# A change to a kernel

A Trainium2 kernel in raw Bass. Each change is traced through the code before it is run; then its result is given, and at the end why.

## The inputs

From the reference program:

~~~python
kernel_name = 'mk_gnn_preln_d4_gnn_r8_104db3'
~~~

The reference program's inputs, by name, type and shape:

~~~text
x: float32 [6250, 128]
src: int32 [106250]
dst: int32 [106250]
edge_weight: float32 [106250]
L0_gnn_Wq: float32 [128, 128]
L0_gnn_bq: float32 [128]
L0_gnn_Wk: float32 [128, 128]
L0_gnn_bk: float32 [128]
L0_gnn_Wv: float32 [128, 128]
L0_gnn_bv: float32 [128]
L0_gnn_Ws: float32 [128, 128]
L0_gnn_bs: float32 [128]
L0_gnn_Wg: float32 [384, 1]
L0_gnn_bg: float32 [1]
L0_gnn_gamma: float32 [128]
L0_gnn_beta: float32 [128]
L0_gnn_alpha: float32 []
L1_gnn_mlp_w1: float32 [256, 64]
L1_gnn_mlp_b1: float32 [64]
L1_gnn_mlp_w2: float32 [64, 1]
L1_gnn_mlp_b2: float32 [1]
L1_gnn_conv_w: float32 [128, 128]
L1_gnn_conv_b: float32 [128]
L2_gnn_W1: float32 [128, 128]
L2_gnn_b1: float32 [128]
L2_gnn_W2: float32 [128, 128]
L2_gnn_b2: float32 [128]
L3_gnn_W: float32 [4, 128, 32]
L3_gnn_a_l: float32 [4, 32, 1]
L3_gnn_a_r: float32 [4, 32, 1]
L3_gnn_bias: float32 [128]
~~~

## The kernel

This version passes the check below. Parts that the changes do not touch are left out, as marked.

~~~python
import concourse.bass as bass
from concourse import mybir
from contextlib import ExitStack
fp32 = mybir.dt.float32
bf16 = mybir.dt.bfloat16
i32 = mybir.dt.int32
ALU = mybir.AluOpType
ACT = mybir.ActivationFunctionType
AX = mybir.AxisListType.X
P = 128
N = 6250
E = 106250
F = 128
H = 4
D = F // H
NB = -(-N // P)
NTAIL = N - (NB - 1) * P
NPAD = NB * P
# ... lines 19 to 23 left out
ROWS = NPAD + P
GB = 7
GROUPS = NB // GB
# ... lines 27 to 30 left out
SCALE = 1.0 / float(D) ** 0.5
assert NB % GB == 0 and T % CH == 0 and BATCHES % 2 == 0
class Chain:
    def __init__(self, eng, sem, start=0):
        self.eng, self.sem, self.start, self.n = eng, sem, start, 0
    def link(self, ins):
        self.n += 1
        ins.then_inc(self.sem, 1)
        self.eng.wait_ge(self.sem, self.start + self.n)
class Phase(ExitStack):
    def __init__(self, nc):
        super().__init__()
        self.nc, self.sems = nc, []
    def __exit__(self, *exc):
        if self.sems and exc[0] is None:
            self.nc.clear_and_free_semaphores(self.sems)
            self.nc.all_engine_barrier()
        return super().__exit__(*exc)
def gnn_kernel(nc, a, out):
    ctx = ExitStack()
    def sb(name, shape, dt=fp32, where=None):
        return (where or ctx).enter_context(nc.sbuf_tensor(name, shape, dt))
    def ps(where, name, shape):
        return where.enter_context(nc.psum_tensor(name, shape, fp32))
    def sem(where, name):
        s = nc.alloc_semaphore(name)
        where.sems.append(s)
        return s
# ... lines 59 to 61 left out
    tab_ax = dram("tab_ax", [ROWS, F // 2 + F])
# ... lines 63 to 68 left out
    with ctx:
        x_nat = sb("x_nat", [P, NB, F])
        keep = sb("keep", [P, NB, F])
        acc = sb("acc", [P, ROWS])
# ... lines 73 to 77 left out
        ident = sb("ident", [P, P])
        dinv = sb("dinv", [P, 2 * NB])
        w_of = {k: sb("w_" + k, [P, n]) for k, n in (("gate", 2 * F), ("gcn", F), ("mid", F), ("gat", F + 2 * H))}
        b_gate = sb("b_gate", [P, 2 * F])
        wgs = sb("wgs", [P, F])
        wgc = sb("wgc", [P, 1])
# ... lines 84 to 86 left out
        row_of = {k: sb("r_" + k, [P, F]) for k in ("gamma", "beta", "gcn", "mid", "gat", "out", "mlp")}
        col = sb("col", [P, 3])
        near, near_stack = {}, {}
# ... lines 90 to 148 left out
                def _(ae):
                    for to, of in loads[:len(loads) // 2 - 1:-1]:
                        ae.dma_start(to, of).then_inc(s_ld, 16)
                    ae.wait_ge(s_zero, 1)
                    for k, name in enumerate(("L3_gnn_a_l", "L3_gnn_a_r")):
                        for h in range(H):
                            ae.dma_start(att[h * D:(h + 1) * D, k * H + h:k * H + h + 1], a[name][h]).then_inc(s_att, 16)
                    for t in tabs:
                        ae.dma_start(t[NPAD:ROWS, :], zero[:, 0:t.shape[1]]).then_inc(s_pad, 16)
# ... lines 158 to 186 left out
                def _(pool):
                    nc.gpsimd.iota(iota[:], [[1, P]], base=0, channel_multiplier=0,
                                   allow_small_or_imprecise_dtypes=True).then_inc(s_io, 1)
                    nc.gpsimd.iota(minus_p[:], [[0, 1]], base=0, channel_multiplier=-1,
                                   allow_small_or_imprecise_dtypes=True)
                    nc.gpsimd.iota(minus_q[:], [[0, 1]], base=-P, channel_multiplier=-1,
                                   allow_small_or_imprecise_dtypes=True)
                    nc.gpsimd.memset(ident[:], 0.0).then_inc(s_io, 1)
                    pool.wait_ge(s_io, 2)
                    nc.gpsimd.affine_select(out=ident[:], in_=ident[:], compare_op=ALU.not_equal, fill=1.0,
                                            base=0, pattern=[[-1, P]], channel_multiplier=1).then_inc(s_io, 1)
# ... lines 198 to 233 left out
                def _(pe):
                    pe.wait_ge(s_ld, 16 * len(loads))
                    pe.wait_ge(s_io, 3)
                    nc.tensor.transpose(pW[:, 0, :], w_of["gat"][:, 0:F], ident[:]).then_inc(s_gatT, 1)
                    pe.wait_ge(s_gatc, 1)
                    pe.wait_ge(s_att, 16 * 2 * H)
                    nc.tensor.matmul(pW[:, 1, 0:2 * H], gatT[:], att[:], start=True, stop=True).then_inc(s_wa, 1)
        def edge_pass():
            RW, WW, v0 = F // 2 + F, F // 2, F // 2
            RB, LB = 4, 3
# ... lines 244 to 305 left out
                    def _(pool):
                        for n in range(BATCHES):
                            b = n % RB
                            if n >= RB:
                                pool.wait_ge(s_pre, n - RB + 1)
                                pool.wait_ge(s_spill[b], 16 * (n // RB))
                            for u in range(TB):
                                t = n * TB + u
                                nc.gpsimd.indirect_dma_start(
                                    rows[:, b, u, :], None, tab_ax,
                                    bass.IndirectOffsetOnAxis(src_idx[:, t:t + 1], 0)).then_inc(s_rows[b], 16)
# ... lines 317 to 440 left out
        def attend(layer):
# ... lines 442 to 445 left out
            G = 4
# ... lines 447 to 449 left out
            R = {0: LAG + 2, 3: LAG + 9}[layer]
            LB = 3
            LOAD = 8
            FAR = 16
            with Phase(nc) as cx:
# ... lines 455 to 480 left out
                pA = ps(cx, L + "pA", [P, 2, G, P])
# ... lines 482 to 519 left out
                with nc.Block() as block:
# ... lines 521 to 541 left out
                    def _(pool):
                        for g in range(NG):
                            if g >= R:
                                pool.wait_ge(s_wrow, g - R + 1)
                            for u in range(G):
                                t = g * G + u
                                nc.gpsimd.indirect_dma_start(
                                    rows[:, g % R, u, :], None, table,
                                    bass.IndirectOffsetOnAxis(src_idx[:, t:t + 1], 0)).then_inc(s_rows[g % R], 16)
# ... lines 551 to 602 left out
                    def _(act_e):
# ... lines 604 to 614 left out
                        def one_hot(g):
                            if g >= 2:
                                act_e.wait_ge(s_sum, g - 1)
                            for u in range(G):
                                t = g * G + u
                                last = nc.scalar.activation(hotA[:, g % 2, u, :], iota[:], ACT.Square, scale=-1.0,
                                                            bias=local[:, t:t + 1])
# ... lines 622 to 640 left out
                    def _(dve):
# ... lines 642 to 730 left out
                        def add(g, u):
                            n = added(g - 1) if g else 1
                            at = ats[g * G % LOAD:g * G % LOAD + G]
# ... lines 734 to 753 left out
                        if layer == 3:
                            of = near["e"][:].rearrange("p (b h) -> p b h", h=H)
# ... lines 756 to 766 left out
                        for s in range(STEPS):
# ... lines 768 to 770 left out
                            if g >= 0 and g * G % LOAD == 0:
                                _, ats = nc.values_load_multi_w_load_instructions(
# ... lines 773 to 794 left out
        def weighted_sums(name):
            with Phase(nc) as cx:
                L = name + "_"
                RB, LB, SB = 3, 4, 3
# ... lines 799 to 810 left out
                pA = ps(cx, L + "pA", [P, SB, TB, P])
# ... lines 812 to 824 left out
                s_scaled = sem(cx, L + "s_scaled")
                with nc.Block() as block:
                    @block.sync
                    def _(sp):
                        def load_line(n):
                            if n >= LB:
                                sp.wait_ge(s_lo, n - LB + 1)
                            sp.dma_start(line[:, n % LB, :], bass.AP(tensor=src_lo.tensor, offset=n * (TB * P),
                                                                     ap=[[0, P], [1, TB * P]])).then_inc(s_line[n % LB], 16)
                        for n in range(LB - 1):
                            load_line(n)
                        for n in range(BATCHES):
                            if n >= RB:
                                sp.wait_ge(s_wrow, n - RB + 1)
                            sp.dma_start(rows[:, n % RB], spill[:, n * TB:(n + 1) * TB, :]).then_inc(s_rows[n % RB], 16)
                            if n + LB - 1 < BATCHES:
                                load_line(n + LB - 1)
                    @block.gpsimd
                    def _(pool):
# ... lines 844 to 858 left out
                    def _(pe):
# ... lines 860 to 887 left out
                    def _(act_e):
                        for n in range(BATCHES):
                            b = n % SB
                            if n >= SB:
                                act_e.wait_ge(s_sum, n - SB + 1)
                            for u in range(TB):
                                t = n * TB + u
                                last = nc.scalar.activation(hot[:, b, u, :], iota[:], ACT.Square, scale=-1.0,
                                                            bias=local[:, t:t + 1])
                            last.then_inc(s_square, 1)
                            act_e.wait_ge(s_square, n + 1)
                            nc.scalar.activation(hot[:, b], hot[:, b], ACT.Relu, scale=-1.0, bias=one[:]
                                                 ).then_inc(s_hot, 1)
                    @block.vector
                    def _(dve):
# ... lines 903 to 943 left out
                        for n in range(BATCHES + 3):
                            if n >= 3:
                                _, at = nc.values_load_multi_w_load_instructions(
# ... lines 947 to 957 left out
        def convolve(name):
            G, HOTS, R, LOAD = 4, 4, 8, 16
# ... lines 960 to 978 left out
            with Phase(nc) as cx:
# ... lines 980 to 983 left out
                turned = sb(L + "turned", [P, G * P], fp32, cx)
# ... lines 985 to 991 left out
                pA = ps(cx, L + "pA", [P, HOTS, G, P])
# ... lines 993 to 1011 left out
                with nc.Block() as block:
                    @block.sync
                    def _(sp):
                        def lines(k):
                            if k >= 1:
                                sp.wait_ge(s_code, k)
                            for to, of in ((lo, src_lo), (hi1, src_hi)):
                                sp.dma_start(to[:], bass.AP(tensor=of.tensor, offset=X0 + k * G * P,
                                                            ap=[[0, P], [1, G * P]])).then_inc(s_lines, 16)
                        lines(0)
                        for k in range(1, XG):
                            lines(k)
                    @block.gpsimd
                    def _(pool):
                        for g in range(NF):
                            if g >= R:
                                pool.wait_ge(s_sum, place["f", g - R] + 1)
                            for u in range(G):
                                t = g * G + u
                                nc.gpsimd.indirect_dma_start(
                                    rows[:, g % R, u, :], None, tab_row,
                                    bass.IndirectOffsetOnAxis(src_idx[:, t:t + 1], 0)).then_inc(s_rows[g % R], 16)
                    @block.scalar
                    def _(ae):
# ... lines 1036 to 1046 left out
                        for i in range(GROUPS):
                            of = keep[:, i * GB:(i + 1) * GB, :]
# ... lines 1049 to 1057 left out
                    def _(pe):
# ... lines 1059 to 1076 left out
                        for q, (kind, g) in enumerate(order):
# ... lines 1078 to 1085 left out
                            if kind == "f":
                                pe.wait_ge(s_rows[g % R], 16 * G * (g // R + 1))
                                of = rows[:, g % R]
                            else:
                                pe.wait_ge(s_x, g + 1)
                                of = rows_x[:, g % 2]
# ... lines 1092 to 1096 left out
                    def _(dve):
# ... lines 1098 to 1118 left out
                        def split(i):
                            of = keep[:, i * GB:(i + 1) * GB, :]
# ... lines 1121 to 1134 left out
                        done = 1
                        for q, (kind, g) in enumerate(order):
# ... lines 1137 to 1139 left out
                            if kind != "f":
                                _, at_x = nc.values_load_multi_w_load_instructions(
                                    base[0:1, t0:t0 + G], engines=[dve.engine], min_val=0, max_val=N,
                                    skip_runtime_bounds_check_because="base holds nodes")
                            elif t0 % LOAD == 0:
                                _, ats = nc.values_load_multi_w_load_instructions(
# ... lines 1146 to 1151 left out
                            for u in range(G):
                                at = ats[(t0 + u) % LOAD] if kind == "f" else at_x[u]
                                dve.wait_ge(s_add, done)
                                nc.vector.tensor_tensor(acc[:, bass.ds(at, P)], acc[:, bass.ds(at, P)],
                                                        pA[:, q % HOTS, u, :], ALU.add).then_inc(s_add, 1)
# ... lines 1157 to 1159 left out
        def node_phase(kind):
# ... lines 1161 to 1165 left out
            SW = {"in": 2 * F, "gate": F // 2 + F, "gat": F + H}.get(kind, 1)
# ... lines 1167 to 1170 left out
            RING = 4
            with Phase(nc) as cx:
                L = kind + "_"
                hb = sb(L + "hb", [P, 2, GB, F], fp32, cx)
                tmp = sb(L + "tmp", [P, GB, F], fp32, cx)
                hT = sb(L + "hT", [P, GB * P], fp32, cx)
                stats = sb(L + "stats", [P, GB, 6], fp32, cx)
                mv = sb(L + "mv", [P, GB, 2], fp32, cx)
                rss = sb(L + "rss", [P, 2, GB], fp32, cx)
                nbs = sb(L + "nbs", [P, 2, GB], fp32, cx)
                spacer = sb(L + "spacer", [P, 1], fp32, cx)
                slab = sb(L + "slab", [P, 2, GB, SW], fp32, cx)
                pA = ps(cx, L + "pA", [P, GB + 1, P])
                pH = ps(cx, L + "pH", [P, 8, P])
                pG = ps(cx, L + "pG", [P, RING, 4 * F])
                s_c = sem(cx, L + "s_c")
                s_sums = sem(cx, L + "s_sums")
                s_read = sem(cx, L + "s_read")
                s_var = sem(cx, L + "s_var")
                s_std = sem(cx, L + "s_std")
                s_nb = sem(cx, L + "s_nb")
                s_h = sem(cx, L + "s_h")
                s_ht = sem(cx, L + "s_ht")
                s_hT = sem(cx, L + "s_hT")
                s_mm = sem(cx, L + "s_mm")
                s_evd = sem(cx, L + "s_evd")
                s_eva = sem(cx, L + "s_eva")
                s_st = [sem(cx, L + f"s_st{b}") for b in range(2)]
                s_x = sem(cx, L + "s_x")
                if kind == "gate":
                    tm2 = sb(L + "tm2", [P, GB, F], fp32, cx)
                    gskip = sb(L + "gskip", [P, 2, GB, F], fp32, cx)
                    zskip = sb(L + "zskip", [P, GB], fp32, cx)
# ... lines 1204 to 1206 left out
                    s_skip = sem(cx, L + "s_skip")
                    s_z = sem(cx, L + "s_z")
                    s_gate = sem(cx, L + "s_gate")
                    s_var1 = sem(cx, L + "s_var1")
                    s_std1 = sem(cx, L + "s_std1")
                    s_nb1 = sem(cx, L + "s_nb1")
                    s_n1 = sem(cx, L + "s_n1")
                    s_scaled = sem(cx, L + "s_scaled")
                    s_affine = sem(cx, L + "s_affine")
                def of_group(v, g):
                    return v[:, g * GB:(g + 1) * GB, :]
                def rows_of(table, g, c0, c1):
                    return of_group(table[0:NPAD, c0:c1].rearrange("(b p) c -> p b c", p=P), g)
# ... lines 1220 to 1222 left out
                with nc.Block() as block:
                    @block.sync
                    def _(sp):
                        for g in range(GROUPS):
                            b = g % 2
                            if kind == "out":
# ... lines 1229 to 1231 left out
                                sp.dma_start(out[g * GB * P:end * P, :].rearrange("(b p) f -> p b f", p=P),
                                             x_nat[:, g * GB:end, :]).then_inc(s_st[b], 16)
                                if last:
                                    sp.dma_start(out[(NB - 1) * P:N, :], x_nat[0:NTAIL, NB - 1, :]
                                                 ).then_inc(s_st[1 - b], 16)
                                continue
                            if by_dve:
                                sp.wait_ge(s_evd, (g + 1) * GB)
                            if by_act:
                                sp.wait_ge(s_eva, (g + 1) * GB)
                            for table, c0, c1, at in stores:
                                of = slab[:, b, :, at:at + c1 - c0] if slabbed else of_group(keep, g)
                                sp.dma_start(rows_of(table, g, c0, c1), of).then_inc(s_st[b], 16)
                        m = max(len(stores), 1)
                        sp.wait_ge(s_st[0], 16 * m * ((GROUPS + 1) // 2))
                        sp.wait_ge(s_st[1], 16 * m * (GROUPS // 2) + (16 if kind == "out" else 0))
                    @block.gpsimd
                    def _(pool):
                        if kind == "gate":
                            def skip_part(g):
                                if g >= 2:
                                    pool.wait_ge(s_z, g - 1)
                                nc.gpsimd.tensor_tensor(gskip[:, g % 2], of_group(keep, g),
                                                        wgs[:].unsqueeze(1).to_broadcast([P, GB, F]), ALU.mult
                                                        ).then_inc(s_skip, 1)
                            def affine(g):
                                for u in range(GB):
                                    pool.wait_ge(s_n1, g * GB + u + 1)
                                    nc.gpsimd.tensor_tensor(tm2[:, u, :], tm2[:, u, :], row_of["gamma"][:], ALU.mult
                                                            ).then_inc(s_scaled, 1)
                                    if u >= 1:
                                        pool.wait_ge(s_scaled, g * GB + u)
                                        nc.gpsimd.tensor_tensor(tm2[:, u - 1, :], tm2[:, u - 1, :], row_of["beta"][:],
                                                                ALU.add)
                                pool.wait_ge(s_scaled, (g + 1) * GB)
                                nc.gpsimd.tensor_tensor(tm2[:, GB - 1, :], tm2[:, GB - 1, :], row_of["beta"][:], ALU.add
                                                        ).then_inc(s_affine, 1)
# ... lines 1269 to 1274 left out
                    def _(pe):
                        def turn_sums(g):
                            if g >= 1:
                                pe.wait_ge(s_read, g)
                            for u in range(GB):
                                at = (g * GB + u) * P
# ... lines 1281 to 1288 left out
                            last.then_inc(s_sums, 1)
                        if sums:
                            turn_sums(0)
                        for g in range(GROUPS):
# ... lines 1293 to 1296 left out
                            pe.wait_ge(s_h, g + 1)
                            if g >= 1:
                                pe.wait_ge(s_hT, g)
                            for u in range(GB):
                                last = nc.tensor.transpose(pH[:, u, :], hb[:, g % 2, u, :], ident[:])
                            last.then_inc(s_ht, 1)
                            pe.wait_ge(s_hT, g + 1)
                            for u in range(GB):
                                n = g * GB + u
                                if n >= RING and by_dve:
                                    pe.wait_ge(s_evd, n - RING + 1)
                                if n >= RING and by_act:
                                    pe.wait_ge(s_eva, n - RING + 1)
                                nc.tensor.matmul(pG[:, n % RING, 0:cols], hT[:, u * P:(u + 1) * P], w_of[kind][:],
                                                 start=True, stop=True).then_inc(s_mm, 1)
                    @block.scalar
                    def _(ae):
                        def normalise(g):
                            rs, nb = rss[:, g % 2], nbs[:, g % 2]
                            ae.wait_ge(s_var, g + 1)
                            nc.scalar.activation(rs, rs, ACT.Sqrt).then_inc(s_std, 1)
                            ae.wait_ge(s_nb, g + 1)
                            if g >= 2:
                                ae.wait_ge(s_ht, g - 1)
                            for u in range(GB):
                                last = nc.scalar.activation(hb[:, g % 2, u, :], x_nat[:, g * GB + u, :], ACT.Relu,
                                                            scale=rs[:, u:u + 1], bias=nb[:, u:u + 1])
                            last.then_inc(s_h, 1)
                        def gate(g):
                            ae.wait_ge(s_z, g + 1)
                            nc.scalar.activation(z[:, 1, :], z[:, 0, :], ACT.Sigmoid, bias=col[:, 1:2]).then_inc(s_gate, 1)
                            ae.wait_ge(s_var1, g + 1)
                            nc.scalar.activation(rs1[:], rs1[:], ACT.Sqrt).then_inc(s_std1, 1)
                            ae.wait_ge(s_nb1, g + 1)
                            for u in range(GB):
                                nc.scalar.activation(tm2[:, u, :], tmp[:, u, :], ACT.Identity, scale=rs1[:, u:u + 1],
                                                     bias=nb1[:, u:u + 1]).then_inc(s_n1, 1)
                        def turned(g):
                            ae.wait_ge(s_ht, g + 1)
                            if g >= 1:
                                ae.wait_ge(s_mm, g * GB)
                            nc.scalar.activation(hT[:, 0:4 * P].rearrange("p (u n) -> p u n", n=P), pH[:, 0:4, :], ACT.Copy)
                            nc.scalar.activation(hT[:, 4 * P:GB * P].rearrange("p (u n) -> p u n", n=P), pH[:, 4:GB, :],
                                                 ACT.Copy).then_inc(s_hT, 1)
                        def evict(g):
                            b = g % 2
                            if slabbed and kind != "gate" and g >= 2:
                                ae.wait_ge(s_st[b], 16 * len(stores) * (g // 2))
                            for u in range(GB):
                                n = g * GB + u
                                p = pG[:, n % RING, :]
                                ae.wait_ge(s_mm, n + 1)
                                if kind == "gate":
                                    ae.wait_ge(s_evd, n + 1)
# ... lines 1351 to 1354 left out
                                else:
                                    last = nc.scalar.activation(keep[:, n, :], p[:, 0:F], ACT.Copy,
                                                                scale=dinv[:, NB + n:NB + n + 1])
                                last.then_inc(s_eva, 1)
# ... lines 1359 to 1372 left out
                    def _(dve):
# ... lines 1374 to 1376 left out
                        def moments(of, rs, nb, var, std, done, g):
# ... lines 1378 to 1380 left out
                            nc.vector.memset(spacer[:], 0.0)
                            for u in range(GB):
                                last = nc.vector.bn_aggr(mv[:, u, :], stats[:, u, :])
                            c.link(last)
                            nc.vector.tensor_scalar(rs, mv[:, :, 1], 1e-5, None, ALU.add).then_inc(var, 1)
                            dve.wait_ge(std, g + 1)
                            c.link(nc.vector.reciprocal(rs, rs))
                            nc.vector.scalar_tensor_tensor(nb, mv[:, :, 0], -1.0, rs, ALU.mult, ALU.mult).then_inc(done, 1)
                        def own_moments(g):
                            moments(of_group(x_nat, g), rss[:, g % 2], nbs[:, g % 2], s_var, s_std, s_nb, g)
                        def mix(g):
                            agg, ki = pA[:, 0:GB, :], of_group(keep, g)
                            dve.wait_ge(s_skip, g + 1)
                            c.link(nc.vector.tensor_reduce(zskip[:], gskip[:, g % 2], AX, ALU.add))
                            dve.wait_ge(s_sums, g + 1)
                            nc.vector.tensor_tensor(z[:, 0, :], pA[:, GB, 0:GB], zskip[:], ALU.add).then_inc(s_z, 1)
                            c.link(nc.vector.tensor_tensor(tm2[:], ki, agg, ALU.subtract))
                            dve.wait_ge(s_gate, g + 1)
                            for u in range(GB):
                                last = nc.vector.scalar_tensor_tensor(tmp[:, u, :], tm2[:, u, :], z[:, 1, u:u + 1],
                                                                      pA[:, u, :], ALU.mult, ALU.add)
                            last.then_inc(s_read, 1)
                            dve.wait_ge(s_read, g + 1)
                            moments(tmp, rs1[:], nb1[:], s_var1, s_std1, s_nb1, g)
                        def join(g):
                            xi = of_group(x_nat, g)
                            dve.wait_ge(s_affine, g + 1)
                            c.link(nc.vector.tensor_scalar(tmp[:], tm2[:], 0.0, col[:, 2:3], ALU.min, ALU.mult))
                            c.link(nc.vector.scalar_tensor_tensor(tmp[:], tm2[:], 0.0, tmp[:], ALU.max, ALU.add))
                            c.link(nc.vector.tensor_tensor(xi, xi, tmp[:], ALU.add))
                            own_moments(g)
                        def combine(g):
                            xi = of_group(x_nat, g)
                            dve.wait_ge(s_sums, g + 1)
                            if kind == "out":
                                nc.vector.tensor_tensor(xi, pA[:, 0:GB, :], over_blocks(row_of["out"][:]), ALU.add
                                                        ).then_inc(s_x, 1)
                                dve.wait_ge(s_x, g + 1)
                                dve.sem_inc(s_read, 1)
                                return
                            to = hb[:, g % 2] if kind == "mid" else tmp[:]
                            if kind == "mid" and g >= 2:
                                dve.wait_ge(s_ht, g - 1)
                            for u in range(GB):
                                n = g * GB + u + (0 if kind == "gcn" else NB)
                                last = nc.vector.scalar_tensor_tensor(to[:, u, :], pA[:, u, :], dinv[:, n:n + 1],
                                                                      row_of[kind][:], ALU.mult, ALU.add)
                            last.then_inc(s_read, 1)
                            dve.wait_ge(s_read, g + 1)
                            if kind == "mid":
                                dve.sem_inc(s_h, 1)
                                return
                            if kind == "gat":
                                c.link(nc.vector.scalar_tensor_tensor(tmp[:], tmp[:], 0.1, tmp[:], ALU.mult, ALU.max))
                            c.link(nc.vector.tensor_tensor(xi, xi, tmp[:], ALU.add))
                            own_moments(g)
                        def evict(g):
                            b = g % 2
                            if g >= 2:
                                dve.wait_ge(s_st[b], 16 * len(stores) * (g // 2))
                            for u in range(GB):
                                n = g * GB + u
                                p = pG[:, n % RING, :]
                                dve.wait_ge(s_mm, n + 1)
                                if kind == "in":
                                    nc.vector.tensor_tensor(slab[:, b, u, :], p[:, 0:2 * F], b_in[:, 0:2 * F], ALU.add)
                                    nc.vector.tensor_tensor(close[:, n * NW:(n + 1) * NW], p[:, 2 * F:3 * F],
                                                            b_in[:, 2 * F:3 * F], ALU.add)
                                    last = nc.vector.tensor_tensor(keep[:, n, :], p[:, 3 * F:4 * F], b_in[:, 3 * F:4 * F],
                                                                   ALU.add)
                                else:
                                    nc.vector.tensor_tensor(slab[:, b, u, :], p[:, 0:SW], b_gate[:, 0:SW], ALU.add)
                                    last = nc.vector.tensor_tensor(close[:, n * NW:(n + 1) * NW], p[:, SW:SW + NW],
                                                                   b_gate[:, SW:SW + NW], ALU.add)
                                last.then_inc(s_evd, 1)
                        if NW:
                            nc.vector.memset(close[:, NB * NW:(NB + 1) * NW], 0.0)
                        if kind == "gate":
                            mix(0)
                            join(0)
                            for g in range(GROUPS):
                                if g + 1 < GROUPS:
                                    mix(g + 1)
                                evict(g)
                                if g + 1 < GROUPS:
                                    join(g + 1)
                        elif kind == "in":
                            own_moments(0)
                            for g in range(GROUPS):
                                if g + 1 < GROUPS:
                                    own_moments(g + 1)
                                evict(g)
# ... lines 1473 to 1478 stand in the diff
        near_stack["k"].close()
        middle = ctx.enter_context(ExitStack())
# ... lines 1481 to 1487 stand in the diff
        middle.close()
        node_phase("gcn")
        convolve("sum2")
        node_phase("mid")
        convolve("sum3")
        near["e"] = sb("near_e", [P, (NB + 1) * H])
        node_phase("gat")
        attend(3)
        node_phase("out")
_WEIGHTS = ['L0_gnn_Wq', 'L0_gnn_bq', 'L0_gnn_Wk', 'L0_gnn_bk', 'L0_gnn_Wv', 'L0_gnn_bv', 'L0_gnn_Ws', 'L0_gnn_bs',
            'L0_gnn_Wg', 'L0_gnn_bg', 'L0_gnn_gamma', 'L0_gnn_beta', 'L0_gnn_alpha', 'L1_gnn_mlp_w1', 'L1_gnn_mlp_b1',
            'L1_gnn_mlp_w2', 'L1_gnn_mlp_b2', 'L1_gnn_conv_w', 'L1_gnn_conv_b', 'L2_gnn_W1', 'L2_gnn_b1', 'L2_gnn_W2',
            'L2_gnn_b2', 'L3_gnn_W', 'L3_gnn_a_l', 'L3_gnn_a_r', 'L3_gnn_bias']
def kernel(**inputs):
    import numpy as _np
    import concourse.bacc as _bacc
    from concourse import mybir as _mybir
    from concourse.bass_utils import run_bass_kernel_spmd as _run
    def by_tile(v, fill):
        line = _np.full(EP, fill, v.dtype)
        line[:E] = v
        return _np.ascontiguousarray(line.reshape(T, P).T)
    src, dst = _np.asarray(inputs["src"]), _np.asarray(inputs["dst"])
    line = _np.full((1, EP + 2), N, dst.dtype)
    line[0, 0] = line[0, -1] = -1
    line[0, 1:1 + E] = dst
    src_pt = by_tile(src, 0)
    arrays = {"x": _np.ascontiguousarray(inputs["x"]), "src_pt": src_pt, "dst_pt": by_tile(dst, N),
              "src_run": _np.ascontiguousarray(src_pt.T).reshape(P, T),
              "dst_line": line, "ew_pt": by_tile(_np.asarray(inputs["edge_weight"]), 0)}
    for name in _WEIGHTS:
        w = _np.ascontiguousarray(inputs[name])
        arrays[name] = w.reshape(1) if w.ndim == 0 else w
    nc = _bacc.Bacc("TRN2", target_bir_lowering=False, num_devices=1)
    args = {n: nc.dram_tensor("in_" + n, v.shape, _mybir.dt.from_np(v.dtype), kind="ExternalInput").ap()
            for n, v in arrays.items()}
# ... lines 1524 to 1527 left out
~~~

## The check

Each version is built for the chip and then run in the instruction-level simulator with its race detector on. The run must end, and the outputs must be finite and agree with the reference within bounds. A version can fail by a data race, a semaphore race, a deadlock, NaN or inf, wrong values, a read of memory that it has not written, or a refusal by the build. The simulator fills memory that was never written with NaN and refuses most reads of bytes that still belong to an earlier tile.

## Change 1, to the kernel above

~~~diff
--- before.py
+++ after.py
@@ -1473,6 +1473,237 @@
                         else:
                             for g in range(GROUPS):
                                 combine(g)
+        def gate_phase():
+            HF = F // 2
+            RING = 4
+            with Phase(nc) as cx:
+                L = "gate_"
+                hb = sb(L + "hb", [P, 2, GB, F], fp32, cx)
+                tmp = sb(L + "tmp", [P, 2, GB, F], fp32, cx)
+                tm2 = sb(L + "tm2", [P, 2, GB, F], fp32, cx)
+                gskip = sb(L + "gskip", [P, 2, GB, F], fp32, cx)
+                hT = sb(L + "hT", [P, GB * P], fp32, cx)
+                slab = sb(L + "slab", [P, 2, GB, HF], fp32, cx)
+                stats = sb(L + "stats", [P, 2, GB, 6], fp32, cx)
+                mv = sb(L + "mv", [P, 2, GB, 2], fp32, cx)
+                rs = sb(L + "rs", [P, 2, 2, GB], fp32, cx)
+                nb = sb(L + "nb", [P, 2, 2, GB], fp32, cx)
+                z = sb(L + "z", [P, 2, GB], fp32, cx)
+                zgate = sb(L + "zgate", [P, 2, GB], fp32, cx)
+                zskip = sb(L + "zskip", [P, GB], fp32, cx)
+                spacer = sb(L + "spacer", [P, 1], fp32, cx)
+                pA = ps(cx, L + "pA", [P, GB + 1, P])
+                pH = ps(cx, L + "pH", [P, 8, P])
+                pG = ps(cx, L + "pG", [P, RING, 4 * F])
+                s_c = sem(cx, L + "s_c")
+                s_skip = sem(cx, L + "s_skip")
+                s_sums = sem(cx, L + "s_sums")
+                s_z = sem(cx, L + "s_z")
+                s_gate = sem(cx, L + "s_gate")
+                s_read = sem(cx, L + "s_read")
+                s_var1 = sem(cx, L + "s_var1")
+                s_std1 = sem(cx, L + "s_std1")
+                s_nb1 = sem(cx, L + "s_nb1")
+                s_n1 = sem(cx, L + "s_n1")
+                s_scaled = sem(cx, L + "s_scaled")
+                s_affine = sem(cx, L + "s_affine")
+                s_var = sem(cx, L + "s_var")
+                s_std = sem(cx, L + "s_std")
+                s_nb = sem(cx, L + "s_nb")
+                s_h = sem(cx, L + "s_h")
+                s_ht = sem(cx, L + "s_ht")
+                s_hT = sem(cx, L + "s_hT")
+                s_mm = sem(cx, L + "s_mm")
+                s_evd = sem(cx, L + "s_evd")
+                s_eva = sem(cx, L + "s_eva")
+                s_st = [sem(cx, L + f"s_st{b}") for b in range(2)]
+                FIRST = 4
+                def of_group(v, g):
+                    return v[:, g * GB:(g + 1) * GB, :]
+                def rows_of(table, g, c0, c1):
+                    return of_group(table[0:NPAD, c0:c1].rearrange("(b p) c -> p b c", p=P), g)
+                with nc.Block() as block:
+                    @block.sync
+                    def _(sp):
+                        for g in range(GROUPS):
+                            sp.wait_ge(s_eva, (g + 1) * GB)
+                            sp.dma_start(rows_of(tab_ax, g, 0, HF), slab[:, g % 2]).then_inc(s_st[g % 2], 16)
+                            sp.dma_start(rows_of(tab_ax, g, HF, HF + F), of_group(keep, g)).then_inc(s_st[g % 2], 16)
+                        sp.wait_ge(s_st[0], 32 * ((GROUPS + 1) // 2))
+                        sp.wait_ge(s_st[1], 32 * (GROUPS // 2))
+                    @block.gpsimd
+                    def _(pool):
+                        def skip_part(g):
+                            if g >= 2:
+                                pool.wait_ge(s_z, g - 1)
+                            nc.gpsimd.tensor_tensor(gskip[:, g % 2], of_group(keep, g),
+                                                    wgs[:].unsqueeze(1).to_broadcast([P, GB, F]), ALU.mult
+                                                    ).then_inc(s_skip, 1)
+                        def affine(g):
+                            t = tm2[:, g % 2]
+                            for u in range(GB):
+                                pool.wait_ge(s_n1, g * GB + u + 1)
+                                nc.gpsimd.tensor_tensor(t[:, u, :], t[:, u, :], row_of["gamma"][:], ALU.mult
+                                                        ).then_inc(s_scaled, 1)
+                                if u >= 1:
+                                    pool.wait_ge(s_scaled, g * GB + u)
+                                    nc.gpsimd.tensor_tensor(t[:, u - 1, :], t[:, u - 1, :], row_of["beta"][:], ALU.add)
+                            pool.wait_ge(s_scaled, (g + 1) * GB)
+                            nc.gpsimd.tensor_tensor(t[:, GB - 1, :], t[:, GB - 1, :], row_of["beta"][:], ALU.add
+                                                    ).then_inc(s_affine, 1)
+                        skip_part(0)
+                        for g in range(GROUPS):
+                            if g + 1 < GROUPS:
+                                skip_part(g + 1)
+                            affine(g)
+                    @block.tensor
+                    def _(pe):
+                        def turn_sums(g):
+                            if g >= 1:
+                                pe.wait_ge(s_read, g)
+                            for u in range(GB):
+                                at = (g * GB + u) * P
+                                nc.tensor.matmul(pA[:, u, :], acc[:, at:at + P], ident[:], start=True, stop=True)
+                                last = nc.tensor.matmul(pA[:, GB, u:u + 1], acc[:, at:at + P], wgc[:, 0:1],
+                                                        start=True, stop=True)
+                            last.then_inc(s_sums, 1)
+                        def project(g):
+                            if g >= 1:
+                                pe.wait_ge(s_hT, 2 * g)
+                            for u in range(GB):
+                                pe.wait_ge(s_h, g * GB + u + 1)
+                                nc.tensor.transpose(pH[:, u, :], hb[:, g % 2, u, :], ident[:]).then_inc(s_ht, 1)
+                            for u in range(GB):
+                                n = g * GB + u
+                                if u == 0:
+                                    pe.wait_ge(s_hT, 2 * g + 1)
+                                if u == FIRST:
+                                    pe.wait_ge(s_hT, 2 * g + 2)
+                                if n >= RING:
+                                    pe.wait_ge(s_evd, n - RING + 1)
+                                    pe.wait_ge(s_eva, n - RING + 1)
+                                nc.tensor.matmul(pG[:, n % RING, 0:2 * F], hT[:, u * P:(u + 1) * P], w_of["gate"][:],
+                                                 start=True, stop=True).then_inc(s_mm, 1)
+                        turn_sums(0)
+                        for i in range(GROUPS + 1):
+                            if i + 1 < GROUPS:
+                                turn_sums(i + 1)
+                            if i >= 1:
+                                project(i - 1)
+                    @block.scalar
+                    def _(ae):
+                        def gate(g):
+                            ae.wait_ge(s_z, g + 1)
+                            nc.scalar.activation(zgate[:, g % 2, :], z[:, g % 2, :], ACT.Sigmoid, bias=col[:, 1:2]
+                                                 ).then_inc(s_gate, 1)
+                        def deviation(g, k, var, std):
+                            ae.wait_ge(var, g + 1)
+                            nc.scalar.activation(rs[:, k, g % 2], rs[:, k, g % 2], ACT.Sqrt).then_inc(std, 1)
+                        def mixed_norm(g):
+                            ae.wait_ge(s_nb1, g + 1)
+                            for u in range(GB):
+                                nc.scalar.activation(tm2[:, g % 2, u, :], tmp[:, g % 2, u, :], ACT.Identity,
+                                                     scale=rs[:, 0, g % 2, u:u + 1], bias=nb[:, 0, g % 2, u:u + 1]
+                                                     ).then_inc(s_n1, 1)
+                        def normalise(g):
+                            ae.wait_ge(s_nb, g + 1)
+                            if g >= 2:
+                                ae.wait_ge(s_ht, (g - 1) * GB)
+                            for u in range(GB):
+                                nc.scalar.activation(hb[:, g % 2, u, :], x_nat[:, g * GB + u, :], ACT.Relu,
+                                                     scale=rs[:, 1, g % 2, u:u + 1], bias=nb[:, 1, g % 2, u:u + 1]
+                                                     ).then_inc(s_h, 1)
+                        def turned(g):
+                            ae.wait_ge(s_ht, g * GB + FIRST)
+                            if g >= 1:
+                                ae.wait_ge(s_mm, g * GB)
+                            nc.scalar.activation(hT[:, 0:FIRST * P].rearrange("p (u n) -> p u n", n=P), pH[:, 0:FIRST, :],
+                                                 ACT.Copy).then_inc(s_hT, 1)
+                            ae.wait_ge(s_ht, (g + 1) * GB)
+                            nc.scalar.activation(hT[:, FIRST * P:GB * P].rearrange("p (u n) -> p u n", n=P),
+                                                 pH[:, FIRST:GB, :], ACT.Copy).then_inc(s_hT, 1)
+                        def evict(g):
+                            if g >= 2:
+                                ae.wait_ge(s_st[g % 2], 32 * (g // 2))
+                            for u in range(GB):
+                                n = g * GB + u
+                                p = pG[:, n % RING, :]
+                                ae.wait_ge(s_mm, n + 1)
+                                nc.scalar.activation(keep[:, n, :], p[:, HF:HF + F], ACT.Copy)
+                                nc.scalar.activation(slab[:, g % 2, u, :], p[:, 0:HF], ACT.Copy).then_inc(s_eva, 1)
+                        for i in range(GROUPS + 2):
+                            if i < GROUPS:
+                                gate(i)
+                            if i >= 2:
+                                evict(i - 2)
+                            if 1 <= i <= GROUPS:
+                                deviation(i - 1, 1, s_var, s_std)
+                            if i < GROUPS:
+                                deviation(i, 0, s_var1, s_std1)
+                                mixed_norm(i)
+                            if 1 <= i <= GROUPS:
+                                normalise(i - 1)
+                                turned(i - 1)
+                    @block.vector
+                    def _(dve):
+                        c = Chain(dve, s_c)
+                        def variance(of, k, g, var):
+                            for u in range(GB):
+                                last = nc.vector.bn_stats(stats[:, k, u, :], of[:, u, :])
+                            c.link(last)
+                            nc.vector.memset(spacer[:], 0.0)
+                            for u in range(GB):
+                                last = nc.vector.bn_aggr(mv[:, k, u, :], stats[:, k, u, :])
+                            c.link(last)
+                            nc.vector.tensor_scalar(rs[:, k, g % 2], mv[:, k, :, 1], 1e-5, None, ALU.add).then_inc(var, 1)
+                        def scale_shift(k, g, std, done):
+                            dve.wait_ge(std, g + 1)
+                            c.link(nc.vector.reciprocal(rs[:, k, g % 2], rs[:, k, g % 2]))
+                            nc.vector.scalar_tensor_tensor(nb[:, k, g % 2], mv[:, k, :, 0], -1.0, rs[:, k, g % 2],
+                                                           ALU.mult, ALU.mult).then_inc(done, 1)
+                        def gate_input(g):
+                            dve.wait_ge(s_skip, g + 1)
+                            c.link(nc.vector.tensor_reduce(zskip[:], gskip[:, g % 2], AX, ALU.add))
+                            dve.wait_ge(s_sums, g + 1)
+                            nc.vector.tensor_tensor(z[:, g % 2, :], pA[:, GB, 0:GB], zskip[:], ALU.add).then_inc(s_z, 1)
+                            c.link(nc.vector.tensor_tensor(tm2[:, g % 2], of_group(keep, g), pA[:, 0:GB, :], ALU.subtract))
+                        def mix(g):
+                            dve.wait_ge(s_gate, g + 1)
+                            for u in range(GB):
+                                last = nc.vector.scalar_tensor_tensor(tmp[:, g % 2, u, :], tm2[:, g % 2, u, :],
+                                                                      zgate[:, g % 2, u:u + 1], pA[:, u, :],
+                                                                      ALU.mult, ALU.add)
+                            last.then_inc(s_read, 1)
+                            dve.wait_ge(s_read, g + 1)
+                            variance(tmp[:, g % 2], 0, g, s_var1)
+                        def join(g):
+                            xi, t, v = of_group(x_nat, g), tmp[:, g % 2], tm2[:, g % 2]
+                            dve.wait_ge(s_affine, g + 1)
+                            c.link(nc.vector.tensor_scalar(t, v, 0.0, col[:, 2:3], ALU.min, ALU.mult))
+                            c.link(nc.vector.scalar_tensor_tensor(t, v, 0.0, t, ALU.max, ALU.add))
+                            c.link(nc.vector.tensor_tensor(xi, xi, t, ALU.add))
+                            variance(xi, 1, g, s_var)
+                        def evict(g):
+                            for u in range(GB):
+                                n = g * GB + u
+                                dve.wait_ge(s_mm, n + 1)
+                                nc.vector.tensor_tensor(near["b"][:, n * HF:(n + 1) * HF],
+                                                        pG[:, n % RING, HF + F:2 * F], b_gate[:, HF + F:2 * F], ALU.add
+                                                        ).then_inc(s_evd, 1)
+                        nc.vector.memset(near["b"][:, NB * HF:(NB + 1) * HF], 0.0)
+                        for i in range(GROUPS + 2):
+                            if i < GROUPS:
+                                gate_input(i)
+                            if i >= 2:
+                                evict(i - 2)
+                            if 1 <= i <= GROUPS:
+                                join(i - 1)
+                            if i < GROUPS:
+                                mix(i)
+                            if 1 <= i <= GROUPS:
+                                scale_shift(1, i - 1, s_std, s_nb)
+                            if i < GROUPS:
+                                scale_shift(0, i, s_std1, s_nb1)
         node_phase("in")
         first.close()
         attend(0)
@@ -1481,7 +1712,7 @@
         score = sb("score", [P, T], fp32, middle)
         near_stack["b"] = ctx.enter_context(ExitStack())
         near["b"] = sb("near_b", [P, (NB + 1) * (F // 2)], fp32, near_stack["b"])
-        node_phase("gate")
+        gate_phase()
         edge_pass()
         near_stack["b"].close()
         weighted_sums("sum1")
~~~

### Trace

1. Hunks, in order.
 - Hunk 1 adds `gate_phase()`. SBUF: `hb`, `tmp`, `tm2`, `gskip`, `hT`, `slab`, `stats`, `mv`, `rs`, `nb`, `z`, `zgate`, `zskip`, `spacer`. PSUM: `pA`, `pH`, `pG`. It has 22 named semaphores plus two `s_st`. It holds programs for sync, gpsimd, tensor, scalar and vector.
 - Hunk 2 replaces `node_phase("gate")` with `gate_phase()`.

2. Space. With F=128 and GB=7, a [GB, F] block is 3584 bytes per partition.
 - The old large tiles are `hb` 7168, `tmp` 3584, `tm2` 3584, `gskip` 7168, `hT` 3584 and `slab` 2*7*192*4 = 10752. They total 35840.
 - The new ones are 7168 for each of `hb`, `tmp`, `tm2` and `gskip`, then `hT` 3584 and `slab` 2*7*64*4 = 3584. They also total 35840.
 - The small tiles grow by a few hundred bytes.
 - PSUM: `pA` [8,128] fp32 is 4 KiB, two banks. `pH` is two and `pG` is four, one bank per ring entry. That is eight of eight, as before. Space closes.

3. Does the new pipeline deadlock? NB=49, so GROUPS=7.
 - i=0: DVE runs `gate_input(0)`, then `mix(0)`, which needs `s_gate`>=1. ACT `gate(0)` needs `s_z`>=1, already given. ACT `deviation(0,0)` follows `s_var1`=1, and DVE `scale_shift(0,0)` follows `s_std1`=1.
 - i=1: DVE `join(0)` waits `s_affine`>=1. Pool's `skip_part(1)` has no wait, and `affine(0)` follows `s_n1`=7. ACT takes `s_var`=1, then `s_var1`=2 from `mix(1)`. DVE then scales k=1 and k=0 in that order, which ACT's order permits.
 - PE: `turn_sums(2)` waits `s_read`>=2 from `mix(1)`, then `project(0)` waits `s_h` from `normalise(0)`.
 - i=2: PE n=4, still in `project(0)` of PE's i=1, waits `s_evd`>=1 and `s_eva`>=1. Both evictions come right after `gate_input(2)` and `gate(2)`, so they arrive.
 - i=7 and i=8: `join(6)`, `project(6)` and `evict(6)` finish the chains. Final `s_st` values are 32*4=128 and 32*3=96, matching four even and three odd groups with two DMAs each. No cycle exists.

4. Are the doubled buffers reused safely?
 - `tmp[:, g%2]` is rewritten in `mix(g)`. Its ACT reader of group g-2 precedes the `s_affine` that `join(g-2)` waited for.
 - `rs[:,1,g%2]` is rewritten in `join(g)` at i=g+1. `evict(g-1)` just before waits `s_mm`, which follows `s_h` of group g-1 and so `normalise(g-2)`.
 - `zgate` is rewritten by `gate(g)` after `s_z`=g+1, and `mix(g-2)` followed its `zgate` reads with `dve.wait_ge(s_read, g + 1)` at its own g.
 - `gskip` is guarded by `pool.wait_ge(s_z, g - 1)`, after the linked reduce.
 - `hb` waits `s_ht` (g-1)*7. `hT` waits `s_mm` g*7. `pH` waits `s_hT` 2g.
 These close.

5. Does the split transpose copy touch a bank that PE is writing? `turned` reads `pH[:, 0:FIRST, :]` at `s_ht`=7g+4 while PE writes u=4..6. Four 128-column fp32 tiles fill one 2 KiB bank, so u=0..3 and u=4..6 lie in different banks. The second copy waits `(g + 1) * GB`. This closes.

6. Stores. `sp` waits `s_eva` (g+1)*7. The increment sits on the `slab` copy, issued after the `keep` copy on ACT; the Trainium skill calls that engine's queue strict FIFO, and `s_eva` of a later tile follows both. `slab` reuse waits 32*(g//2), both DMAs of group g-2. For g=2 that is 32 on `s_st[0]`, and group 2's DMAs cannot be issued earlier, so no foreign increments meet the wait. This closes.

7. Do dropped terms change values? The old DVE eviction added `b_gate[:, 0:SW]` with SW=192. The new ACT copies of columns 0:64 and 64:192 add nothing; only 192:256 gets `b_gate`. The lines that fill `b_gate` are left out, so it is not shown whether columns 0:192 are zero. An edge MLP needs its first bias only once, and the `near["b"]` half keeps it. No finding rests on this.

8. Does eviction share a bank between two engines? The old ACT eviction had
 `if kind == "gate": ae.wait_ge(s_evd, n + 1)`
 after the `s_mm` wait, so ACT came after DVE on each tile. The old body, lines 1351 to 1354, is left out.
 - The new ACT eviction has `ae.wait_ge(s_mm, n + 1)`, then reads `p[:, HF:HF+F]` and `p[:, 0:HF]`.
 - The new DVE eviction has `dve.wait_ge(s_mm, n + 1)`, then reads `pG[:, n % RING, HF + F:2 * F]`.
 - Is there another wait between the pair? For n=0, ACT is in `evict(0)` at i=2 after `gate(2)`, with only `s_mm`>=1. DVE is in `evict(0)` after `gate_input(2)`, with only `s_mm`>=1. Neither tests the other's `s_evd` or `s_eva`; PE does, at n>=4.
 - Both read bank n%4 of `pG` on all 128 partitions: columns 0:192 by ACT, 192:256 by DVE.

9. Does disjoint reading help? The bytes do not overlap and neither side writes. The Trainium skill's PSUM page says a collision goes by bank and quadrant, not address: ScalarE reading with VectorE reading raises the error even on disjoint columns, and the hardware does not arbitrate.
 - Middle trip n=24: both engines are released by `s_mm`=25 onto bank 0.
 - Last trip n=48: both are released by `s_mm`=49 onto bank 0.
 The overlap is available on all 49 tiles. When both engines wait for the same matmul, they start together.

10. Other shared banks. `pA` is read by DVE only, and PE rewrites it after `s_read`. `pH` is read by ACT only. PE refills a `pG` bank only after both `s_evd` and `s_eva`. Vector operands have at most one PSUM input: `mix` takes `tm2` and `zgate` from SBUF and `pA` from PSUM. GpSimd touches only SBUF. These close.

11. Weighing. Counts, buffers, stores and space hold. The standing fault is the unordered ACT and DVE access to one `pG` bank, where the former code had a wait on `s_evd`. It is first possible at n=0. The remaining doubt is whether the check flags two reads of one bank, and secondly the unseen `b_gate` columns. The forecast is a PSUM bank conflict, reported as a race.

Verdict before the run: it fails with a data race (chance of passing: 38 in 100).

### Result

The version failed with a data race.

~~~text
PsumBankConflict: PSUM bank conflict (core 0): Activation READ(gate_pG) and the earlier DVE READ(gate_pG) both use PSUM bank 4, partitions 0-31, and nothing orders them: the earlier instruction is DVE instruction #2855 and engine Activation is only synchronized with DVE instructions through #2853.
Prior Instruction I-33700 : DVE TensorTensor wait:S[gate_s_mm]>=1 out=[dt.float32@near_b_set:[[3200, 128], [1, 64]]] in=[dt.float32@gate_pG_set+192:[[2048, 128], [1, 64]], dt.float32@b_gate_set+192:[[256, 128], [1, 64]]] op=AluOpType.add  update:S[gate_s_evd]++1
Current Instruction I-33280 : ACT Activation wait:S[gate_s_mm]>=1 out=[dt.float32@keep_set:[[6272, 128], [1, 128]]] in=[dt.float32@gate_pG_set+64:[[2048, 128], [1, 128]], 0, 1, 0] func=ActivationFunctionType.Copy 
~~~

## Trying a fix

Step 8 found this fault: Activation's `gate_pG` read at offset 64 and DVE instruction #2855 at offset 192 share bank 4, both released by `gate_s_mm` >= 1. ACT's eviction must first wait for the tile's `s_evd`, the order that the former code had.

~~~diff
--- before.py
+++ after.py
@@ -1630,4 +1630,5 @@
                                 p = pG[:, n % RING, :]
                                 ae.wait_ge(s_mm, n + 1)
+                                ae.wait_ge(s_evd, n + 1)
                                 nc.scalar.activation(keep[:, n, :], p[:, HF:HF + F], ACT.Copy)
                                 nc.scalar.activation(slab[:, g % 2, u, :], p[:, 0:HF], ACT.Copy).then_inc(s_eva, 1)
~~~

Both ACT copies of tile n now follow DVE's read, and PE refills the bank only after both counts. DVE reaches `evict(i - 2)` after `gate_input(i)`, which ACT's `gate(i)` already needs; matmul n needs ACT only through tile n-4, so no cycle forms. No space or count changes. The left risk is values: the bias columns 0:192 are no longer added, and their fill is left out. Chance of passing: 86 in 100.

The patched version passed the check.

The run confirms that one added wait closes the bank conflict, and the bias-free ACT copies stay within the bounds; the patched version was not run on a chip. It cures the fault, giving up the overlap of the two reads of one tile. PE's `s_evd` wait and ACT's `s_mm` wait are now implied. The forecast's "needs ACT only through tile n-4" is false: matmul n also waits `s_h` and `s_hT`, raised by `normalise` and `turned`; both precede that group's `evict` on ACT, so no cycle forms.

## Why change 1 failed

The rule goes by bank and quadrant, for reads against reads and for disjoint columns too; it stands on the Trainium skill's PSUM page and in the message. A wait shared by two engines orders neither against the other.

Before the change, the gate branch's `ae.wait_ge(s_evd, n + 1)` put ACT after DVE on each tile.

On a chip the harm comes when the two reads overlap: by that page they raise `PSUM_COLLISION` and mostly return wrong data.

The trace in hindsight. Steps 8 and 9 decided it, with the right pair at n=0.

Step 1 is false: "22 named semaphores plus two `s_st`"; there are 21.

Step 9 is false in "they start together": `s_mm` only permits both, and either engine may still be busy. Its "bank 0" is ring slot 0; the message names PSUM bank 4.

The result settles step 11's doubt: two reads are flagged.

Step 7's guess rested on the left-out fill of `b_gate`. The patched version keeps the same bias-free ACT copies, so they agree with the reference within the check's bounds. In step 8 the old eviction's body was left out, but the `s_evd` wait was printed.

To carry over. When two engines access one PSUM bank in the same 32-partition quadrant, check that a wait, or a chain of waits, puts one access after the other has completed, even if both only read and their columns are disjoint; a shared wait on the matmul orders neither.
